# A change to a kernel

A Trainium2 kernel in Tile. Each change is traced through the code before it is run; then its result is given, and at the end why.

## The inputs

From the reference program:

~~~python
kernel_name = 'mk_gnn_preln_d1_gnn_r8_57709c'
_drawn_inputs = setup_inputs
def setup_inputs(seed: int=0):
    np.random.seed(seed)
    _w = jnp.asarray
    def _rec_inputs():
        import jax
        import jax.numpy as jnp
        _gk = jax.random.key(seed)
        x = -0.0003713 + 1 * jax.random.normal(jax.random.fold_in(_gk, 1), (12500, 128), jnp.float32)
        src = jax.random.randint(jax.random.fold_in(_gk, 2), (200000,), 0, 12500, jnp.int32)
        dst = jax.random.randint(jax.random.fold_in(_gk, 3), (200000,), 0, 12500, jnp.int32)
        _o = jnp.argsort(dst, stable=True)
        src = src[_o]
        dst = dst[_o]
        return (x, src, dst)
    x, src, dst = _rec_inputs()
    def _L0_gnn_setup():
        import jax, jax.numpy as jnp
        import numpy as np
        N, E, D, H = (12500, 75000, 128, 512)
        key = jax.random.key(seed)
        ks = jax.random.split(key, 9)
        s = 0.05
        return {'z': jax.random.normal(ks[0], (N, D), dtype=jnp.float32), 'edge_index': jax.random.randint(ks[1], (2, E), 0, N, dtype=jnp.int64), 'Wg': jax.random.normal(ks[2], (D, D), dtype=jnp.float32) * s, 'Ws': jax.random.normal(ks[3], (D, D), dtype=jnp.float32) * s, 'bg': jnp.zeros((D,), dtype=jnp.float32), 'W1': jax.random.normal(ks[4], (D, H), dtype=jnp.float32) * s, 'b1': jnp.zeros((H,), dtype=jnp.float32), 'W2': jax.random.normal(ks[5], (H, H), dtype=jnp.float32) * s, 'b2': jnp.zeros((H,), dtype=jnp.float32), 'W3': jax.random.normal(ks[6], (H, D), dtype=jnp.float32) * s, 'b3': jnp.zeros((D,), dtype=jnp.float32)}
    _L0_gnn_all = _L0_gnn_setup()
    _L0_gnn_in = {k: v for k, v in _L0_gnn_all.items() if k in ('Wg', 'Ws', 'bg', 'W1', 'b1', 'W2', 'b2', 'W3', 'b3')}
    del _L0_gnn_all
    return {'x': x, 'src': src, 'dst': dst, 'L0_gnn_Wg': _L0_gnn_in['Wg'], 'L0_gnn_Ws': _L0_gnn_in['Ws'], 'L0_gnn_bg': _L0_gnn_in['bg'], 'L0_gnn_W1': _L0_gnn_in['W1'], 'L0_gnn_b1': _L0_gnn_in['b1'], 'L0_gnn_W2': _L0_gnn_in['W2'], 'L0_gnn_b2': _L0_gnn_in['b2'], 'L0_gnn_W3': _L0_gnn_in['W3'], 'L0_gnn_b3': _L0_gnn_in['b3']}
def setup_inputs(seed=0):
    import zlib
    import numpy as np
    out = dict(_drawn_inputs(seed))
    spreads = {'L0_gnn_bg': (0.0, 0.1),
     'L0_gnn_b1': (0.0, 0.1),
     'L0_gnn_b2': (0.0, 0.1),
     'L0_gnn_b3': (0.0, 0.1)}
    factors = {}
    for name, (base, spread) in spreads.items():
        noise = np.random.default_rng([zlib.crc32(name.encode()), seed]).standard_normal(out[name].shape)
        drawn = base * np.exp(spread * noise) if base else spread * noise
        out[name] = jnp.asarray(drawn.astype(out[name].dtype))
    for name, factor in factors.items():
        out[name] = (out[name] * factor).astype(out[name].dtype)
    return out
~~~

## The kernel

This version passes the check below. Parts that the changes do not touch are left out, as marked.

~~~python
from contextlib import ExitStack
import concourse.bass as bass
import concourse.tile as tile
from concourse import mybir
from concourse._compat import with_exitstack
F32 = mybir.dt.float32
BF16 = mybir.dt.bfloat16
I32 = mybir.dt.int32
U8 = mybir.dt.uint8
AF = mybir.ActivationFunctionType
ALU = mybir.AluOpType
AX = mybir.AxisListType
PSUM = bass.MemoryType.PSUM
P = 128
EPS = 1e-5
CPR = 16
BLK = 512
PIECE = 10
GRP = 8
NRAW = 10
RAW0 = 256
STEP = 112
AHEAD = 26
LATE, SOON = 28, 14
LEAD = 24
QUICK = 1312
SPREAD = 8
BEHIND = 2
EVERY = 4
AT = 3
SHARES = 75, 90
FROM, ENDS = 30, (1480, 1540)
MARGIN = 28
SUMS_AT, BANK = 1 << 25, 2048
AHEAD_OF_USE = 2
EDGE_BANK = 7
TOGETHER = 4
LOADS = 16
TAB_AT = 17728
WINDOWS = ((0, 144), (1496, 88), (1536, 56), (1552, 40))
W_RAW = 160
W = 24
W_MAX = max(W_RAW, *(w for _, w in WINDOWS))
TILE_EVERY = 14
PAST = 255
MAY_BE_OFF = 240
SEEN = 656
TOLD = 14
EARLY, WINDOW_BUFS = 5, 6
NCOPY = 4
GPIECE = 16
GAHEAD = 3
def windowed(ctx, tc, x, src, dst, Wg, Ws, bg, W1, b1, W2, b2, W3, b3, out, flag):
    nc = tc.nc
    N, D = x.shape
    (E,) = src.shape
    H = W1.shape[1]
    HM = H // P
    NT = -(-N // P)
    NP = NT * P
    ROW = CPR * P
    NROW = -(-E // ROW)
    FULL = E // ROW
    REST = E - FULL * ROW
    NCH = -(-E // P)
    LAST = E - (NCH - 1) * P
    NCOL = NROW * CPR
# ... lines 68 to 71 left out
    def raw(c):
        return RAW0 <= c < RAW1 and (c - RAW0) % STEP < GRP
    def first(w, span=per):
        return (span - w) // 2
    def window(c):
        if raw(c):
            return per * (c - c % GRP) + first(W_RAW, per * GRP), W_RAW
        w = [w for c0, w in WINDOWS if c0 <= c][-1]
        return per * c + first(w), w
    each = E // N
    spans = [(first(W_RAW, per * GRP) - per * GRP, W_RAW + per * GRP), *((first(w) - per, w + per) for _, w in WINDOWS)]
# ... lines 83 to 91 left out
    slots = [c for c in range(AT, NCH, EVERY) if FROM <= c < max(ENDS) and not raw(c)]
    within = [sum(c < end for c in slots) for end in ENDS]
    owed = [0.5] * 3
    for c in slots:
        shares = [n / k * (c < end) for n, k, end in zip(SHARES, within, ENDS)]
        owed = [o + n for o, n in zip(owed, [*shares, 1 - sum(shares)])]
        kind = max(range(3), key=lambda k: owed[k])
# ... lines 99 to 101 left out
    apart = sum(lanes, [])
    blocks, n = [], 0
    for w in [BLK] * (N // BLK - 1) + [BLK // 2] + [P] * 2 + [P - 16]:
        blocks.append((n, w))
        n += w
    blocks.append((n, N - n))
    assert 0 < N - n <= P
    reach = [[] for _ in blocks]
    for c in range(NCH):
        lo, w = window(c)
        for b, (n, m) in enumerate(blocks):
            if lo < n + m and lo + w > n:
                reach[b].append(c)
    across = [[c for c in reach[b] if c in reach[b + 1]] for b in range(len(blocks) - 1)] + [[]]
    inside = [[c for c in cs if c not in across[b] and (b == 0 or c not in across[b - 1])] for b, cs in enumerate(reach)]
    assert all(sum(c in cs for cs in across + inside) == 1 for c in range(NCH))
    def edge_span(b):
        spans = [window(c) for c in across[b]]
        return min(lo for lo, _ in spans), max(lo + w for lo, w in spans)
    CYCLE = BLK // per
    evenly = [b for b in range(len(blocks) - 1) if (b + 1) * BLK == blocks[b + 1][0]]
    edge_from = min((c - CYCLE * b for b in evenly for c in across[b]), default=0)
    edge_long = max((c - CYCLE * b for b in evenly for c in across[b]), default=0) - edge_from + 1
    SPOTS = range(CPR, max(across[evenly[-1]]) // CPR * CPR + CPR)
    def origin(b, at_edge):
        if at_edge:
            return blocks[b + 1][0] - BLK // 2 if b in evenly else edge_span(b)[0]
        return blocks[b][0]
    for b, (n, m) in enumerate(blocks):
        for at_edge, cs in enumerate((inside[b], across[b])):
# ... lines 132 to 135 left out
    dram = ctx.enter_context(tc.tile_pool(name="dram", bufs=1, space=bass.MemoryType.DRAM))
    const = ctx.enter_context(tc.tile_pool(name="const", bufs=1))
    raws = ctx.enter_context(tc.tile_pool(name="raws", bufs=1))
    rows_in = ctx.enter_context(tc.tile_pool(name="rows_in", bufs=AHEAD))
    ps_c = ctx.enter_context(tc.tile_pool(name="ps_c", bufs=1, space=PSUM))
    ps_a = ctx.enter_context(tc.tile_pool(name="ps_a", bufs=2, space=PSUM))
    ps_m = ctx.enter_context(tc.tile_pool(name="ps_m", bufs=4, space=PSUM))
    ps_b = ctx.enter_context(tc.tile_pool(name="ps_b", bufs=1, space=PSUM))
    rsrc = const.tile([P, NRAW, GRP], I32, name="rsrc")
    rdst = const.tile([P, NRAW, GRP], I32, name="rdst")
# ... lines 146 to 149 left out
    setup = tc.tile_pool(name="setup", bufs=1)
    sp = setup.__enter__()
    jp = sp.tile([P, P], I32, name="jp")
    nc.gpsimd.iota(jp, pattern=[[1, P]], base=0, channel_multiplier=-1)
    lane_i = sp.tile([P, W_MAX], I32, name="lane_i")
    nc.gpsimd.iota(lane_i, pattern=[[1, W_MAX]], base=0, channel_multiplier=0)
    chunk_i = sp.tile([NROW, CPR], I32, name="chunk_i")
    nc.gpsimd.iota(chunk_i, pattern=[[1, CPR]], base=0, channel_multiplier=CPR)
    cycle_i = sp.tile([NROW, CPR], I32, name="cycle_i")
    nc.gpsimd.iota(cycle_i, pattern=[[1, CPR]], base=CYCLE - edge_from, channel_multiplier=CPR)
    raw_i = sp.tile([P, NRAW], I32, name="raw_i")
    nc.gpsimd.iota(raw_i, pattern=[[per * STEP, NRAW]], base=window(RAW0)[0], channel_multiplier=0)
    raw_rows = []
    for g in range(NRAW):
        t = raws.tile([P, GRP, D], F32, name=f"raw{g}")
# ... lines 165 to 170 left out
    ident = const.tile([P, P], F32, name="ident")
    nc.vector.tensor_scalar(ident, jp, 0.0, None, op0=ALU.is_equal)
    eps = const.tile([P, 1], F32, name="eps")
    nc.vector.memset(eps, EPS)
    shared = ps_c.tile([P, BLK], F32, name="shared")
# ... lines 176 to 178 left out
    nc.vector.tensor_copy(lane, lane_i)
    def flat(t):
        return t.rearrange("p a b -> p (a b)")
    htab = dram.tile([NP, D], F32, name="htab")
    bytes_at = dram.tile([ahead_of + NROW * ROW + past_end], U8, name="bytes_at")
    tab = const.tile([P, NP], F32, name="tab")
    scol = const.tile([P, NCOL], I32, name="scol")
    places = const.tile([NROW, CPR // EVERY, P], I32, name="places")
    dloc = const.tile([P, NCOL], F32, name="dloc")
    partner = const.tile([P, NROW, CPR // EVERY], F32, name="partner")
    OHS = 5
    oh_bufs = [const.tile([P, GRP, W], F32, name=f"oh{i}") for i in range(OHS)]
    near = const.tile([P, NRAW, GRP], F32, name="near")
    degs = const.tile([P, NT], F32, name="degs")
    found = const.tile([P, NT], F32, name="found")
    firsts = const.tile([NROW, CPR], F32, name="firsts")
    bases = const.tile([NROW, CPR], I32, name="bases")
    spots = const.tile([NROW, CPR], I32, name="spots")
    zeros = const.tile([P, P], BF16, name="zeros")
    nc.vector.memset(zeros, 0.0)
    begins = const.tile([1, NT], I32, name="begins")
    parity = const.tile([P, 2], F32, name="parity")
    for i in range(2):
        nc.vector.tensor_scalar(parity[:, i : i + 1], jp[:, :1], -1.0, float(i * P), op0=ALU.mult, op1=ALU.add)
    def spread(f, k):
        return f[:, :, None].to_broadcast([P, k, D])
    def centre(pool, xt, k, stats, bufs=2):
        nc.vector.tensor_reduce(stats[:, 0], xt, AX.X, ALU.add)
        nc.vector.scalar_tensor_tensor(xt, spread(stats[:, 0], k), -1.0 / D, xt, op0=ALU.mult, op1=ALU.add)
        sq = (pool.tile([P, PIECE, D], F32, name="sq") if bufs > 1 else pool.tile([P, GRP, W_RAW], F32, name="ohr", bufs=1)[:, :, :D])[:, :k]
        if bufs > 1:
            nc.scalar.activation(sq, xt, AF.Square)
        else:
            nc.vector.tensor_tensor(sq, xt, xt, op=ALU.mult)
        nc.vector.tensor_reduce(stats[:, 1], sq, AX.X, ALU.add)
    def factors(stats):
        nc.scalar.activation(stats[:, 1], stats[:, 1], AF.Sqrt, bias=eps, scale=1.0 / D)
        nc.vector.reciprocal(stats[:, 1], stats[:, 1])
    def scale(h, xt, k, stats):
        nc.vector.scalar_tensor_tensor(h, xt, 0.0, spread(stats[:, 1], k), op0=ALU.max, op1=ALU.mult)
    with tc.tile_pool(name="ln", bufs=2) as ln:
        def indices(name, a, pad, keep):
            r = sp.tile([NROW, ROW], I32, name="idx_raw")
# ... lines 222 to 233 left out
            else:
                r8 = sp.tile([NROW, ROW], U8, name="r8")
# ... lines 236 to 238 left out
                past = sp.tile([1, max(ahead_of, past_end)], U8, name="past")
# ... lines 240 to 242 left out
            rf = sp.tile([NROW, ROW], F32, name="idx_f")
            nc.vector.tensor_copy(rf, r)
            if name == "dst":
                by_chunk = rf.rearrange("r (q p) -> r q p", p=P)
                nc.vector.tensor_copy(firsts, by_chunk[:, :, 0])
                base = sp.tile([NROW, CPR], F32, name="base")
# ... lines 249 to 252 left out
                for shift, span, add in (
                    (BLK, 2 * BLK, SUMS_AT + BANK), (BLK // 2, BLK, SUMS_AT + EDGE_BANK * BANK)
                ):
                    i = sp.tile([NROW, CPR], I32, name=f"in_bank{len(in_bank)}")
                    nc.vector.tensor_scalar(i, base, float(shift), None, op0=ALU.add)
                    nc.vector.tensor_scalar(i, i, span - 1, None, op0=ALU.bitwise_and)
                    f = sp.tile([NROW, CPR], F32, name=f"in_bank_f{len(in_bank)}")
# ... lines 260 to 263 left out
                at_edge = sp.tile([NROW, CPR], F32, name="at_edge")
# ... lines 265 to 268 left out
                nc.vector.tensor_tensor(
                    by_chunk, by_chunk, base[:, :, None].to_broadcast([NROW, CPR, P]), op=ALU.subtract
                )
            for q0 in range(0, CPR, 4):
                p = ps_m.tile([P, 4, P], F32, name="pm")
                for q in range(4):
                    nc.tensor.transpose(p[:, q, :NROW], rf[:, (q0 + q) * P : (q0 + q + 1) * P], ident[:NROW, :NROW])
                keep(q0, p[:, :, :NROW].rearrange("p q r -> p r q"))
            if name == "dst":
                firsts_of = sp.tile([NROW, CPR // EVERY, P], F32, name="firsts_of")
                nc.vector.memset(firsts_of[:, :, : P // 2], -1.0)
                nc.vector.tensor_copy(firsts_of[:, :, P // 2 :], by_chunk[:, AT::EVERY, : P // 2])
                p = ps_m.tile([P, 4, P], F32, name="pm")
                for q in range(CPR // EVERY):
                    nc.tensor.transpose(p[:, q, :NROW], firsts_of[:, q, :], ident[:NROW, :NROW])
                nc.vector.tensor_copy(partner, p[:, : CPR // EVERY, :NROW].rearrange("p q r -> p r q"))
        def by_row(t):
            return t.rearrange("p (r q) -> p r q", q=CPR)
        def keep_src(q0, p):
            nc.vector.tensor_copy(by_row(scol)[:, :, q0 : q0 + 4], p)
        def keep_dst(q0, p):
            nc.vector.tensor_copy(by_row(dloc)[:, :, q0 : q0 + 4], p)
        pieces = [(0, 4), (4, PIECE - 4)] + [(t, min(PIECE, NT - t)) for t in range(PIECE, NT, PIECE)]
        for i, (t0, k) in enumerate(pieces):
            xt = ln.tile([P, PIECE, D], F32, name="xt", bufs=3)
            whole = min(N - t0 * P, k * P) // P
            rest = min(N - t0 * P, k * P) - whole * P
            if rest:
                nc.vector.memset(xt[:, whole, :], 0.0)
            nc.sync.dma_start(xt[:, :whole, :], x[t0 * P : (t0 + whole) * P, :].rearrange("(t p) d -> p t d", p=P))
            if rest:
                nc.sync.dma_start(xt[:rest, whole, :], x[(t0 + whole) * P : N, :])
            if i == 1:
                indices("src", src, 0, keep_src)
            stats = ps_a.tile([P, BLK], F32, name="agg")[:, : 2 * k].rearrange("p (s t) -> p s t", s=2)
# ... lines 304 to 306 left out
            h = ln.tile([P, PIECE, D], F32, name="h", bufs=2)
            scale(h[:, :k], xt, k, stats)
            nc.sync.dma_start(htab[t0 * P : (t0 + k) * P, :].rearrange("(t p) d -> p t d", p=P), h[:, :k])
            for a in range(0, k, 4):
                n = min(4, k - a)
                p = ps_m.tile([P, 4, P], F32, name="pm")
                for t in range(n):
                    nc.tensor.transpose(p[:, t, :], h[:, a + t, :], ident)
                nc.scalar.copy(tab[:, (t0 + a) * P : (t0 + a + n) * P], p[:, :n, :].rearrange("p t n -> p (t n)"))
        number = sp.tile([NROW, CPR], F32, name="number")
        nc.vector.tensor_copy(number, chunk_i)
        lo, hi, more = (sp.tile([NROW, CPR], F32, name=n) for n in ("lo", "hi", "more"))
# ... lines 319 to 325 left out
        nc.vector.tensor_scalar(lo, lo, 0.0, None, op0=ALU.max)
        nc.vector.tensor_scalar(hi, hi, float(N - W), None, op0=ALU.min)
        indices("dst", dst, pad_dst, keep_dst)
        steps = dloc[:, RAW0:RAW1].rearrange("p (u k) -> p u k", k=STEP)
        nc.vector.tensor_copy(near, steps[:, :, :GRP])
        nc.vector.tensor_tensor(
            steps[:, :, :GRP], rdst, raw_i[:, :, None].to_broadcast([P, NRAW, GRP]), op=ALU.subtract
        )
    setup.__exit__(None, None, None)
    wg = const.tile([P, D], F32, name="wg")
    nc.scalar.dma_start(wg, Wg)
    ws = const.tile([P, D], F32, name="ws")
    nc.scalar.dma_start(ws, Ws)
    w1 = const.tile([P, H], F32, name="w1")
    nc.scalar.dma_start(w1, W1)
    w2 = const.tile([P, HM, H], F32, name="w2")
    nc.scalar.dma_start(w2, W2.rearrange("(k p) f -> p k f", p=P))
    w3 = const.tile([P, HM, D], F32, name="w3")
    nc.scalar.dma_start(w3, W3.rearrange("(k p) f -> p k f", p=P))
    bgc = const.tile([P, 1], F32, name="bgc")
    nc.scalar.dma_start(bgc, bg.rearrange("(p o) -> p o", o=1))
    b1c = const.tile([P, HM], F32, name="b1c")
    b2c = const.tile([P, HM], F32, name="b2c")
    for m in range(HM):
        nc.scalar.dma_start(b1c[:, m : m + 1], b1[m * P : (m + 1) * P].rearrange("(p o) -> p o", o=1))
        nc.scalar.dma_start(b2c[:, m : m + 1], b2[m * P : (m + 1) * P].rearrange("(p o) -> p o", o=1))
    b3c = const.tile([P, 1], F32, name="b3c")
    nc.scalar.dma_start(b3c, b3.rearrange("(p o) -> p o", o=1))
    first_only = const.tile([P, 2], F32, name="first_only")
    nc.vector.memset(first_only[:, :1], -1.0)
    nc.vector.memset(first_only[:, 1:], 0.0)
    both_first = const.tile([P, 2], F32, name="both_first")
    nc.vector.memset(both_first[:, :1], 1.0)
    nc.vector.memset(both_first[:, 1:], 0.0)
    ident_ones = const.tile([P, 1], F32, name="ident_ones")
    nc.vector.memset(ident_ones, 1.0)
    ed = ctx.enter_context(tc.tile_pool(name="ed", bufs=3))
    ml = ctx.enter_context(tc.tile_pool(name="ml", bufs=2))
    rows_t, ohs, acc = {}, {}, {}
    class pe:
        def matmul(*a, **k):
            tc.keep_in_program_order(nc.tensor.matmul(*a, **k))
        def transpose(*a, **k):
            tc.keep_in_program_order(nc.tensor.transpose(*a, **k))
    def sp_dma(*a):
        tc.keep_in_program_order(nc.sync.dma_start(*a))
    def gather(c):
        r = rows_in.tile([P, D], F32, name="rows")
        nc.gpsimd.indirect_dma_start(
            out=r, out_offset=None, in_=htab,
            in_offset=bass.IndirectOffsetOnAxis(ap=scol[:, c : c + 1], axis=0),
        )
        rows_t[c] = r
    def offsets(lane, c, p0):
        r, q = divmod(c, CPR)
        kind = (mybir.EngineType.Activation, mybir.EngineType.DVE)[lane]
        loads, vs = nc.values_load_multi_w_load_instructions(
            places[r : r + 1, q // EVERY, p0 : p0 + LOADS], engines=[kind], min_val=TAB_AT,
            max_val=TAB_AT + (N - 1) * 4,
            skip_runtime_bounds_check_because="src holds rows of x, as the indirect DMAs take it to",
        )
        for ld in loads:
            if lane and last:
                tc.add_manual_dep(
# ... lines 390 to 393 left out
        vs = [v.with_bounds(min_val=TAB_AT, max_val=TAB_AT + (N - 1) * 4, guaranteed_mod_val=0, out_of_modulus=4) for v in vs]
        return enumerate(vs, p0)
    columns, last = {}, []
    def two(lane, c, p0):
        by_pair = columns[c].rearrange("p (t i) -> p i t", t=2)
        at_v = dict(offsets(lane, c, p0))
        for p in range(p0, p0 + LOADS, 2):
            a, b = (tab[:, bass.ds((at_v[q] - TAB_AT) // 4, 1)] for q in (p, p + 1))
            yield p, by_pair[:, p // 2], a, b
    def column_copies():
        for c in lanes[0]:
            columns[c] = ed.tile([P, P], F32, name="cols1", bufs=4)
            for p0 in range(0, P, LOADS):
                for p, to, a, b in two(0, c, p0):
                    act.activation(to, both_first, AF.Identity, bias=b, scale=a)
                    if (p + 2) % TOGETHER == 0:
                        yield
    def column_pairs():
        for c in lanes[1]:
            columns[c] = ed.tile([P, P], F32, name="cols2", bufs=6)
            for p0 in range(0, P, LOADS):
                for p, to, a, b in two(1, c, p0):
                    last[:] = [tc.keep_in_program_order(nc.vector.scalar_tensor_tensor(
                        to, first_only, a, b.to_broadcast([P, 2]), op0=ALU.mult, op1=ALU.subtract
                    ))]
                yield
    def turn(c):
        pt, both = ps_m.tile([P, 4, P], F32, name="pm"), columns.pop(c)
        pe.transpose(pt[:, 0, :], both, ident)
        r = ed.tile([P, D], F32, name="turned", bufs=6)
        act.activation(r, pt[:, 0, :], AF.Copy, scale=-1.0 if c in lanes[0] else 1.0)
        rows_t[c] = r
    class act:
        def activation(*a, **k):
            tc.keep_in_program_order(nc.scalar.activation(*a, **k))
        def copy(*a):
            tc.keep_in_program_order(nc.scalar.copy(*a))
    def raw_stats(i):
        return stats_raw[:, :, i * GRP : (i + 1) * GRP]
    def raw_scaled(i):
        h = raw_rows[i]
        scale(h, h, GRP, raw_stats(i))
        for j in range(GRP):
            rows_t[RAW0 + i * STEP + j] = h[:, j]
    nearby, newest = {}, []
    def onehot(g):
        k = min(GRP, NCH - g * GRP)
        is_raw = raw(g * GRP)
        w = W_RAW if is_raw else W
        oh = ed.tile([P, GRP, W_RAW], F32, name="ohr", bufs=1) if is_raw else oh_bufs[g % OHS]
        newest[:] = [nc.vector.tensor_tensor(
            oh[:, :k, :w], lane[:, None, :w].to_broadcast([P, k, w]),
            dloc[:, g * GRP : g * GRP + k][:, :, None].to_broadcast([P, k, w]), op=ALU.is_equal,
        )]
        for c in range(g * GRP, g * GRP + k):
            if c in lanes[0] or c in lanes[1]:
                r, q = divmod(c, CPR)
                nc.vector.scalar_tensor_tensor(
                    oh[:, c % GRP, :W], lane[:, :W], partner[:, r, q // EVERY : q // EVERY + 1], oh[:, c % GRP, :W],
# ... lines 453 to 455 left out
    def told_begins():
        less = flat(ed.tile([P, GRP, W_RAW], F32, name="ohr", bufs=1)).bitcast(U8)
        less = less[:NROW, : NT * CPR].rearrange("r (t q) -> r t q", q=CPR)
        nc.vector.scalar_tensor_tensor(
            less, firsts[:, None, :].to_broadcast([NROW, NT, CPR]), 1.0 / P,
            lane[:NROW, :NT, None].to_broadcast([NROW, NT, CPR]), op0=ALU.mult, op1=ALU.is_lt,
        )
        many = degs[:NROW, :]
        nc.vector.tensor_reduce(many, less, AX.X, ALU.add)
        p = flat(ps_m.tile([P, 4, P], F32, name="pm"))
        pe.matmul(p[:1, :NT], ident_ones[:NROW], many, start=True, stop=True)
        nc.vector.tensor_scalar(begins, p[:1, :NT], float(P), float(ahead_of - P - MAY_BE_OFF), op0=ALU.mult, op1=ALU.add)
    told = {}
    def seen(t):
# ... lines 470 to 478 left out
        w = ed.tile([P, SEEN], U8, name="nearby", bufs=WINDOW_BUFS)
        at_v = bytes_at[bass.ds(told.pop(t), (P - 1) * each + SEEN)]
        sp_dma(w, bass.AP(tensor=at_v.tensor, offset=at_v.offset, ap=[[each, P], [1, SEEN]]))
        nearby[t] = w
    def tallied(t):
# ... lines 484 to 487 left out
        if newest:
            tc.add_manual_dep(
# ... lines 490 to 496 left out
    def checked():
# ... lines 498 to 501 left out
        ext = const.tile([P, 2, k], F32, name="ext")
        nc.vector.memset(ext, 0.0)
        for i, (part, w) in enumerate(parts):
# ... lines 505 to 510 left out
        worst = const.tile([P, 2], F32, name="worst")
# ... lines 512 to 514 left out
    def outside(worst):
        k = N - (NT - 1) * P
        nc.vector.tensor_reduce(worst[:, 1:], found[:, : NT - 1], AX.X, ALU.add)
        nc.vector.tensor_tensor(worst[:k, 1:], worst[:k, 1:], found[:k, NT - 1 :], op=ALU.add)
        p = flat(ps_m.tile([P, 4, P], F32, name="pm"))
        pe.matmul(p[:1, :2], ident_ones, worst, start=True, stop=True)
        missed = const.tile([1, 1], F32, name="missed")
        nc.vector.tensor_scalar(missed, p[:1, 1:2], float(E), None, op0=ALU.not_equal)
        nc.vector.tensor_tensor(flag, p[:1, :1], missed, op=ALU.max)
    rds = {}
    def count(b):
        n, m = blocks[b]
        t0, t1 = n // P, -(-(n + m) // P)
        dg = flat(ps_m.tile([P, 4, P], F32, name="pm"))
        for t in range(t0, t1):
            pe.transpose(dg[:, (t - t0) * P : (t - t0 + 1) * P], degs[:, t : t + 1].to_broadcast([P, P]), ident)
        rd = ml.tile([P, BLK], F32, name="rd", bufs=2)
        act.copy(rd[:, :m], dg[:, n - t0 * P : n - t0 * P + m])
        rds[b] = rd
    edge = {}
    places_of = {}
    def fetch(c):
        r, q = divmod(c, CPR)
        k = next((i for i in range(q, CPR) if raw(r * CPR + i) or r * CPR + i == NCH), CPR)
        least, most = (SUMS_AT, SUMS_AT + 8 * BANK - 4) if c in SPOTS else (0, N - W)
        loads, vs = nc.values_load_multi_w_load_instructions(
            (spots if c in SPOTS else bases)[r : r + 1, q:k], engines=[mybir.EngineType.PE], min_val=least, max_val=most,
            skip_runtime_bounds_check_because="brought between its ends on VectorE",
        )
        for ld in loads:
            tc.keep_in_program_order(ld)
        places_of.update(enumerate(vs, c))
    def fetch_ahead(c):
        for d in range(1, AHEAD_OF_USE + 1):
            if c + d < NCH and not raw(c + d) and c + d not in places_of:
                fetch(c + d)
                return
    def place(c, b, at_edge, a0, a1):
        o = origin(b, at_edge)
        lo, w = window(c)
        if raw(c):
            return slice(max(lo, a0) - o, min(lo + w, a1) - o), slice(max(lo, a0) - lo, min(lo + w, a1) - lo)
        if c not in places_of:
            fetch(c)
        most = min(lo + w, a1) - W
        least = min(max(lo, a0), most)
        at_v = places_of.pop(c)
        if c in SPOTS:
            first_at = SUMS_AT + BANK * (EDGE_BANK if at_edge else 2 - b % 2)
            at_v = at_v.with_bounds(
                min_val=first_at + 4 * (least - o), max_val=first_at + 4 * (most - o), guaranteed_mod_val=0, out_of_modulus=4
            )
            return bass.ds((at_v - first_at) // 4, W), slice(0, W)
        return bass.ds(at_v.with_bounds(min_val=least, max_val=most) - o, W), slice(0, W)
    def cleared(pool, name, w, at=0):
        t = pool.tile([P, BLK], F32, name=name)
        pe.matmul(
            t[:, at : at + w], zeros, zeros[:, :1].to_broadcast([P, w]), start=True, stop=False, skip_group_check=True
        )
        return t
    def add(c):
        rows, oh = rows_t.pop(c), ohs[c // GRP][:, c % GRP]
        b = min(b for b, cs in enumerate(reach) if c in cs)
        n, m = blocks[b]
        if c in across[b]:
            e0, e1 = edge_span(b)
            if c == across[b][0]:
                edge[b] = cleared(ps_b, "edge", e1 - e0, e0 - origin(b, True))
            to, of = place(c, b, True, e0, e1)
            pe.matmul(
                edge[b][:, to], rows, oh[:, of], start=False, stop=(c == across[b][-1]), skip_group_check=True
            )
            if c == across[b][-1]:
                sums = ed.tile([P, 288], F32, name="sums", bufs=4)
                e = e0 - origin(b, True)
                act.copy(sums[:, : e1 - e0], edge.pop(b)[:, e : e + e1 - e0])
                edges[b] = sums
            return
        if b not in acc:
            acc[b] = cleared(ps_a, "agg", m)
        to, of = place(c, b, False, n, n + m)
        pe.matmul(
            acc[b][:, to], rows, oh[:, of], start=False, stop=(c == inside[b][-1]), skip_group_check=True
        )
    edges = {}
    def merged(b, mT):
        n, m = blocks[b]
        rd = rds.pop(b)
        parts = []
        if inside[b]:
            spans = [window(c) for c in inside[b]]
            parts.append((max(min(lo for lo, _ in spans), n), min(max(lo + w for lo, w in spans), n + m), acc[b], n))
        for e in (b - 1, b):
            if e >= 0 and across[e]:
                e0, e1 = edge_span(e)
                parts.append((max(e0, n), min(e1, n + m), edges[e], e0))
        cuts = sorted({a for a0, a1, _, _ in parts for a in (a0, a1)})
        for a0, a1 in zip(cuts, cuts[1:]):
# ... lines 613 to 618 left out
            nc.vector.tensor_tensor(out, s, rd[:, a0 - n : a1 - n], op=ALU.mult)
    xss, stores = {}, []
    def own_part(b):
        n0, n = blocks[b]
        whole = n // P
        if n == BLK:
            xb = ml.tile([P, BLK // P, D], F32, name="xb")
        else:
            xb = ml.tile([P, -(-n // P), D], F32, name=f"xs{b}", bufs=1)
        if whole:
            sp_dma(xb[:, :whole, :], x[n0 : n0 + whole * P, :].rearrange("(t p) d -> p t d", p=P))
        if n > whole * P:
            sp_dma(xb[: n - whole * P, whole, :], x[n0 + whole * P : n0 + n, :])
        xss[b] = xb
    mTs, h0s, h1s, h2s, h3s = {}, {}, {}, {}, {}
    def costs(b):
        n = blocks[b][1]
        return n, 4 * (n / 2400 + 0.003), 0.5 + n / 1200 + (BEHIND if at < lanes[0][-1] else 0)
    def wide(b):
        return (P, 2) if blocks[b][1] <= P else (BLK, 1)
    def mean(b):
        n, mm, hop = costs(b)
        yield 0, 0
        size, bufs = wide(b)
        mTs[b] = ml.tile([P, size], F32, name=f"mT_{size}", bufs=bufs)
        merged(b, mTs[b])
    def part0(b):
        n, mm, hop = costs(b)
        n0 = blocks[b][0]
        yield mm, 0
        p0 = flat(ps_m.tile([P, 4, P], F32, name="pm"))
        pe.matmul(p0[:, :n], ws, tab[:, n0 : n0 + n], start=True, stop=False)
        yield mm, n / 90
        pe.matmul(p0[:, :n], wg, mTs.pop(b)[:, :n], start=False, stop=True)
        size, bufs = wide(b)
        h0s[b] = ml.tile([P, size], F32, name=f"h0_{size}", bufs=bufs)
        act.activation(h0s[b][:, :n], p0[:, :n], AF.Relu, bias=bgc)
    def part1(b, spread):
        n, mm, hop = costs(b)
        size, bufs = wide(b)
        h0, h1s[b] = h0s.pop(b), ml.tile([P, HM, size], F32, name=f"h1_{size}", bufs=bufs)
        for m in range(HM):
            if spread and m > 1:
                yield 0, 0
            yield mm, hop if m == 0 else 0
            p1 = flat(ps_m.tile([P, 4, P], F32, name="pm"))
            pe.matmul(p1[:, :n], w1[:, m * P : (m + 1) * P], h0[:, :n], start=True, stop=True)
            act.activation(h1s[b][:, m, :n], p1[:, :n], AF.Tanh, bias=b1c[:, m : m + 1])
    def part2(b):
        n, mm, hop = costs(b)
        size, bufs = wide(b)
        if n == BLK:
            own_part(b)
        h1, h2s[b] = h1s.pop(b), ml.tile([P, HM, size], F32, name=f"h2_{size}", bufs=bufs)
        for m in range(HM):
            p2 = flat(ps_m.tile([P, 4, P], F32, name="pm"))
            for kk in range(HM):
                yield mm, hop if m == 0 and kk == HM - 1 else 0
                pe.matmul(
                    p2[:, :n], w2[:, kk, m * P : (m + 1) * P], h1[:, kk, :n], start=(kk == 0), stop=(kk == HM - 1)
                )
            act.activation(h2s[b][:, m, :n], p2[:, :n], AF.Tanh, bias=b2c[:, m : m + 1])
    def part3(b):
        n, mm, hop = costs(b)
        h2 = h2s.pop(b)
        p3 = flat(ps_m.tile([P, 4, P], F32, name="pm"))
        for kk in range(HM):
            yield mm, hop if kk == HM - 1 else 0
            pe.matmul(p3[:, :n], w3[:, kk, :], h2[:, kk, :n], start=(kk == 0), stop=(kk == HM - 1))
        size, bufs = wide(b)
        h3s[b] = ml.tile([P, size], F32, name=f"h3_{size}", bufs=bufs)
        act.activation(h3s[b][:, :n], p3[:, :n], AF.Identity, bias=b3c)
    def part4(b):
        n0, (n, mm, hop) = blocks[b][0], costs(b)
        k, whole = -(-n // P), n // P
        rest = n - whole * P
        xb, h3 = xss.pop(b), h3s.pop(b)
        yield k * 0.25, hop
        po = ps_m.tile([P, BLK // P, P], F32, name="pm")
        for t in range(k):
            r = min(P, n - t * P)
            pe.matmul(po[:r, t, :], h3[:, t * P : t * P + r], ident, start=True, stop=True, skip_group_check=True)
        o = ml.tile([P, BLK // P, D], F32, name="o")
        if whole:
            nc.vector.tensor_tensor(o[:, :whole], po[:, :whole], xb[:, :whole], op=ALU.add)
            stores.append((at, out[n0 : n0 + whole * P, :].rearrange("(t p) d -> p t d", p=P), o[:, :whole, :]))
        if rest:
            nc.vector.tensor_tensor(o[:rest, whole], po[:rest, whole], xb[:rest, whole], op=ALU.add)
            stores.append((at, out[n0 + whole * P : n0 + n, :], o[:rest, whole, :]))
    def one_by_one(*parts):
        for part in parts:
            yield from part()
    def layers(b, prev, older):
        part = lambda f, *a: lambda: f(*a)
        of = lambda block, *parts: [] if block is None else [part(f, block) for f in parts]
        if reach[b][-1] + LEAD < QUICK:
            return one_by_one(
                part(mean, b), *of(older, part3), part(part0, b), *of(prev, part2), *of(older, part4),
                part(part1, b, True),
            )
        return one_by_one(
            *of(older, part3), *of(prev, part2), *of(older, part4), *of(prev, part3, part4),
            part(mean, b), part(part0, b), part(part1, b, False), *of(b, part2, part3, part4),
        )
    order = [c for c in range(NCH) if not raw(c) and c not in apart]
    def load_times(lane):
        use = [sum(o < c for o in order) for c in lanes[lane]]
        if not use:
            return
        step = (use[-1] - use[0]) // max(1, len(use) - 1)
        use = [max(FROM - 46 + MARGIN, use[0] - step), *use]
        some = LOADS if lane else TOGETHER
        for i in range(len(lanes[lane])):
            for k in range(P // some):
                yield max(FROM - 30, use[i] + (use[i + 1] - use[i]) * k * some // P - (MARGIN + GRP if lane else MARGIN))
    loading = [
        (loads, list(load_times(i))) for i, loads in enumerate((column_copies(), column_pairs()))
# ... lines 736 to 740 left out
    def store(upto):
        while stores and stores[0][0] <= upto:
            sp_dma(*stores.pop(0)[1:])
    def soonest():
        two = work[: 2 if len(work) > 1 and work[1][3] < work[0][3] and work[0][4] else 1]
        return min(two, key=lambda w: max(w[2], now), default=None)
    def go_on(w):
        nonlocal now
        if w:
            now = max(now, w[2]) + w[1]
            w[1:4] = *next(w[0], (None, 0)), w[3] + 1
            w[2] += now
            if w[1] is None:
                work.remove(w)
# ... lines 755 to 760 left out
    for c in range(NCH):
        g = c // GRP
        at = c
        store(c - (SOON if c >= QUICK else LATE))
        if c % GRP == 0 and g + 2 < ngrp:
            onehot(g + 2)
# ... lines 767 to 774 left out
        if c % (GRP // 2) == 0 and g + 2 < ngrp:
            copies, times = loading[1]
            while times and times[0] <= behind:
                times.pop(0)
                next(copies, 0)
        while c % GRP == GRP // 2 and counted < len(blocks) and reach[counted][-1] // GRP <= g + (c >= QUICK):
            count(counted)
            counted += 1
# ... lines 783 to 785 left out
        if not raw(c) and c not in apart:
            behind += 1
            copies, times = loading[0]
            while times and times[0] <= behind:
                times.pop(0)
                next(copies, 0)
            while turns and turns[0][0] <= behind:
                turn(turns.pop(0)[1])
        if c >= QUICK:
            there = 7.5 + 1.251 * (NRAW * GRP + order.index(c)) if c not in apart else 0
            if c == QUICK:
                now = there - SPREAD
            while soonest() and max(now, soonest()[2]) < there:
                go_on(soonest())
            now = max(now, there) + 0.27
        add(c)
        lead = LEAD if c < QUICK else 2
        if done < len(blocks) and (c - lead if across[done] else c) >= reach[done][-1]:
            quick = reach[done][-1] + LEAD >= QUICK
            prev, older = (i if i >= 0 and reach[i][-1] + LEAD < QUICK else None for i in (done - 1, done - 2))
            older = None if quick and prev is None else older
            work.append([layers(done, prev, older), 0, 0, 0, quick and blocks[done][1] <= P])
            done += 1
        if c % TILE_EVERY == 1 and c // TILE_EVERY < NT:
# ... lines 810 to 812 left out
            if c // TILE_EVERY + EARLY < NT:
                seen(c // TILE_EVERY + EARLY)
        if c < QUICK:
            if c % 2 == 0:
                go_on(work[0] if work else None)
                fetch_ahead(c)
        if c == QUICK:
# ... lines 820 to 825 left out
def general(ctx, tc, x, src, dst, Wg, Ws, bg, W1, b1, W2, b2, W3, b3, out):
    nc = tc.nc
    N, D = x.shape
    (E,) = src.shape
    H = W1.shape[1]
    HM = H // P
    assert D == P and H % P == 0
    NT = -(-N // P)
    NP = NT * P
    TAIL = N - (NT - 1) * P
    NR = NP + P
    ROW = CPR * P
    NROW = -(-E // ROW)
    FULL = E // ROW
    REST = E - FULL * ROW
    NGROUP = -(-E // (NCOPY * P))
    assert NROW <= P and NT <= P and TAIL < P and REST
    dram = ctx.enter_context(tc.tile_pool(name="g_dram", bufs=1, space=bass.MemoryType.DRAM))
    const = ctx.enter_context(tc.tile_pool(name="g_const", bufs=1))
    keep = ctx.enter_context(tc.tile_pool(name="g_keep", bufs=1))
    htab = dram.tile([NP, D], F32, name="htab")
    agg = [dram.tile([NR, D], F32, name=f"agg{j}") for j in range(NCOPY)]
    jp = const.tile([P, P], I32, name="jp")
    nc.gpsimd.iota(jp, pattern=[[1, P]], base=0, channel_multiplier=-1)
    ident = const.tile([P, P], F32, name="ident")
    nc.vector.tensor_scalar(ident, jp, 0.0, None, op0=ALU.is_equal)
    before = const.tile([P, P], F32, name="before")
    nc.vector.tensor_scalar(before, jp, 0.0, None, op0=ALU.is_lt)
    lane_i = const.tile([P, P], I32, name="lane_i")
    nc.gpsimd.iota(lane_i, pattern=[[1, P]], base=0, channel_multiplier=0)
    lane = const.tile([P, P], BF16, name="lane")
    nc.vector.tensor_copy(lane, lane_i)
    spare_i = const.tile([P, 1], I32, name="spare_i")
    nc.gpsimd.iota(spare_i, pattern=[[1, 1]], base=NP, channel_multiplier=1)
    spare = const.tile([P, 1], F32, name="spare")
    nc.vector.tensor_copy(spare, spare_i)
    eps = const.tile([P, 1], F32, name="eps")
# ... lines 863 to 865 left out
    for i, (t0, nt) in enumerate(pieces):
        xt = keep.tile([P, nt, D], F32, name=f"x{i}")
        rows = min(N - t0 * P, nt * P)
# ... lines 869 to 875 left out
    cols_pool = tc.tile_pool(name="g_cols", bufs=1)
    cols = cols_pool.__enter__()
    setup = tc.tile_pool(name="g_setup", bufs=1)
    sp = setup.__enter__()
    raw = {}
    for name, a, pad in (("src", src, 0), ("dst", dst, N)):
        r = sp.tile([NROW, ROW], I32, name=f"{name}_raw")
# ... lines 883 to 889 left out
    wg = const.tile([P, D], F32, name="wg")
    nc.scalar.dma_start(wg, Wg)
    ws = const.tile([P, D], F32, name="ws")
    nc.scalar.dma_start(ws, Ws)
    w1 = const.tile([P, H], F32, name="w1")
    nc.scalar.dma_start(w1, W1)
    w2 = const.tile([P, HM, H], F32, name="w2")
    nc.scalar.dma_start(w2, W2.rearrange("(k p) f -> p k f", p=P))
    w3 = const.tile([P, HM, D], F32, name="w3")
    nc.scalar.dma_start(w3, W3.rearrange("(k p) f -> p k f", p=P))
    bgc = const.tile([P, 1], F32, name="bgc")
    nc.scalar.dma_start(bgc, bg.rearrange("(p o) -> p o", o=1))
    b1c = const.tile([P, HM], F32, name="b1c")
    b2c = const.tile([P, HM], F32, name="b2c")
# ... lines 904 to 906 left out
    b3r = const.tile([P, D], F32, name="b3r")
    nc.scalar.dma_start(b3r, bass.AP(tensor=b3.tensor, offset=b3.offset, ap=[[0, P], [1, D]]))
    ZC = NR * D // P // 9
    zero = sp.tile([P, ZC], F32, name="zero")
    nc.gpsimd.memset(zero, 0.0)
    for j in range(NCOPY):
        flat = agg[j].rearrange("(p r) d -> p (r d)", p=P)
# ... lines 914 to 916 left out
    NCOL = NROW * CPR
    dcol = cols.tile([P, NROW, CPR], F32, name="dcol")
    scol = cols.tile([P, NROW, CPR], I32, name="scol")
    ps_tr = tc.tile_pool(name="g_ps_tr", bufs=2, space=PSUM)
    pst = ps_tr.__enter__()
    for name, col in (("src", scol), ("dst", dcol)):
        rf = sp.tile([NROW, ROW], F32, name=f"{name}_f", tag="rf")
        nc.vector.tensor_copy(rf, raw[name])
        for q0 in range(0, CPR, 4):
            p = pst.tile([P, 4, P], F32, name="tr")
# ... lines 927 to 931 left out
    to_spare = cols.tile([P, NCOL], F32, name="to_spare")
    nc.vector.tensor_scalar(to_spare, dcol, -1.0, spare, op0=ALU.mult, op1=ALU.add)
    dint = sp.tile([P, NCOL], I32, name="dint")
    nc.vector.tensor_copy(dint, dcol)
    part = sp.tile([P, NCOL], I32, name="part")
    nc.vector.tensor_scalar(part, dint, P - 1, None, op0=ALU.bitwise_and)
    dlow = cols.tile([P, NCOL], BF16, name="dlow")
    nc.vector.tensor_copy(dlow, part)
    part2 = sp.tile([P, NCOL], I32, name="part2", tag="part")
    nc.vector.tensor_scalar(part2, dint, 7, None, op0=ALU.logical_shift_right)
    dhigh = cols.tile([P, NCOL], BF16, name="dhigh")
    nc.vector.tensor_copy(dhigh, part2)
    hT = []
    with tc.tile_pool(name="g_ln", bufs=2) as ln:
        for i, (t0, nt) in enumerate(pieces):
            st = ln.tile([P, GPIECE, 6], F32, name="st")
            mv = ln.tile([P, GPIECE, 2], F32, name="mv")
# ... lines 949 to 951 left out
            rstd = ln.tile([P, GPIECE], F32, name="rstd")
            shift = ln.tile([P, GPIECE], F32, name="shift")
# ... lines 954 to 958 left out
            h = ln.tile([P, GPIECE, D], F32, name="h")
# ... lines 960 to 964 left out
            ht = keep.tile([P, nt * P], F32, name=f"hT{i}")
            for a in range(0, nt, 4):
                k = min(4, nt - a)
                p = pst.tile([P, 4, P], F32, name="tr")
# ... lines 969 to 977 left out
    rdeg = keep.tile([P, NT], F32, name="rdeg")
    G = NCOPY
    with (
        tc.tile_pool(name="g_ed", bufs=2) as ed,
        tc.tile_pool(name="g_ed_in", bufs=GAHEAD + 1) as ed_in,
        tc.tile_pool(name="g_ps_b", bufs=2, space=PSUM) as ps_b,
        tc.tile_pool(name="g_ps_s", bufs=2, space=PSUM) as ps_s,
        tc.tile_pool(name="g_ps_d", bufs=1, space=PSUM) as ps_d,
    ):
        deg = ps_d.tile([P, NT], F32, name="deg")
        def gather(g):
            rows = ed_in.tile([P, G, D], F32, name="rows")
            for j in range(G):
                c = g * G + j
                nc.gpsimd.indirect_dma_start(
                    out=rows[:, j, :], out_offset=None, in_=htab,
                    in_offset=bass.IndirectOffsetOnAxis(ap=scol[:, c : c + 1], axis=0),
                )
            return rows
        def add(g, rows):
            cs = slice(g * G, (g + 1) * G)
            across = ps_b.tile([P, G, P], F32, name="across")
# ... lines 1000 to 1002 left out
            same = ed.tile([P, G, P], F32, name="same")
# ... lines 1004 to 1006 left out
            dup = ed.tile([P, G, P], F32, name="dup")
            nc.vector.tensor_tensor(dup, same, before[:, None, :].to_broadcast([P, G, P]), op=ALU.mult)
            cnt = ed.tile([P, G], F32, name="cnt")
            nc.vector.tensor_reduce(cnt, dup, AX.X, ALU.add)
            off = ed.tile([P, G], F32, name="off")
            nc.vector.scalar_tensor_tensor(off, cnt, 0.0, to_spare[:, cs], op0=ALU.is_gt, op1=ALU.mult)
            idx = ed.tile([P, G], I32, name="idx", bufs=4)
            nc.vector.tensor_tensor(idx, off, dcol[:, cs], op=ALU.add)
            sums = ps_s.tile([P, G, D], F32, name="sums")
            for j in range(G):
                nc.tensor.matmul(sums[:, j, :], same[:, j, :], rows[:, j, :], start=True, stop=True)
            sums_sb = ed.tile([P, G, D], F32, name="sums_sb", bufs=4)
# ... lines 1019 to 1024 left out
            low = ed.tile([P, G, P], BF16, name="low")
# ... lines 1026 to 1029 left out
            high = ed.tile([P, G, NT], BF16, name="high")
# ... lines 1031 to 1047 left out
    with (
        tc.tile_pool(name="g_ml_in", bufs=3) as ml_in,
        tc.tile_pool(name="g_ml", bufs=2) as ml,
        tc.tile_pool(name="g_ps_t", bufs=2, space=PSUM) as ps_t,
        tc.tile_pool(name="g_ps_m", bufs=4, space=PSUM) as ps_m,
        tc.tile_pool(name="g_ps_o", bufs=2, space=PSUM) as ps_o,
    ):
        for t0 in range(0, NT, 4):
# ... lines 1056 to 1058 left out
            parts = ml_in.tile([P, NCOPY, 4, D], F32, name="parts")
# ... lines 1060 to 1064 left out
            mean = ml.tile([P, 4, D], F32, name="mean")
            nc.vector.tensor_tensor(mean[:, :k], parts[:, 0, :k], parts[:, 1, :k], op=ALU.add)
            other = ml.tile([P, 4, D], F32, name="other")
# ... lines 1068 to 1072 left out
            pt = ps_t.tile([P, 4, P], F32, name="pt")
            for t in range(k):
                nc.tensor.transpose(pt[:, t, :], mean[:, t, :], ident)
            mT = ml.tile([P, 4 * P], F32, name="mT")
            nc.vector.tensor_copy(mT[:, :n], pt[:, :k, :].rearrange("p t n -> p (t n)"))
            p0 = ps_m.tile([P, 4 * P], F32, name="pm")
            nc.tensor.matmul(p0[:, :n], ws, hT[i][:, a * P : a * P + n], start=True, stop=False)
            nc.tensor.matmul(p0[:, :n], wg, mT[:, :n], start=False, stop=True)
            h0 = ml.tile([P, 4 * P], F32, name="h0")
            nc.scalar.activation(h0[:, :n], p0[:, :n], AF.Relu, bias=bgc)
            h1 = ml.tile([P, HM, 4 * P], F32, name="h1")
            for m in range(HM):
                p1 = ps_m.tile([P, 4 * P], F32, name="pm")
                nc.tensor.matmul(p1[:, :n], w1[:, m * P : (m + 1) * P], h0[:, :n], start=True, stop=True)
                nc.scalar.activation(h1[:, m, :n], p1[:, :n], AF.Tanh, bias=b1c[:, m : m + 1])
            h2 = ml.tile([P, HM, 4 * P], F32, name="h2")
            for m in range(HM):
                p2 = ps_m.tile([P, 4 * P], F32, name="pm")
# ... lines 1091 to 1096 left out
            po = ps_o.tile([P, 4, D], F32, name="po")
# ... lines 1098 to 1103 left out
            o = ml.tile([P, 4, D], F32, name="o")
# ... lines 1105 to 1112 left out
def gnn_kernel(ctx: ExitStack, tc: tile.TileContext, *args):
    nc = tc.nc
    keep = ctx.enter_context(tc.tile_pool(name="flags", bufs=1))
    flag = keep.tile([1, 1], I32, name="flag")
    with ExitStack() as inner:
        windowed(inner, tc, *args, flag)
    outside = nc.values_load(flag, min_val=0, max_val=P)
    with tc.If(outside > 0):
        with ExitStack() as inner:
            general(inner, tc, *args)
_INS = [
# ... lines 1124 to 1126 left out
_OUTS = [((12500, 128), "float32")]
def kernel(**inputs):
# ... lines 1129 to 1135 left out
    for name in _INS:
        a = _np.ascontiguousarray(inputs[name])
        arrays[f"in_{name}_dram"] = a
        args.append(nc.dram_tensor(f"in_{name}_dram", a.shape, _mybir.dt.from_np(a.dtype), kind="ExternalInput").ap())
    for i, (shape, dtype) in enumerate(_OUTS):
        dt = _mybir.dt.from_np(_np.dtype(dtype))
        args.append(nc.dram_tensor(f"out_{i}_dram", shape, dt, kind="ExternalOutput").ap())
# ... lines 1143 to 1148 left out
~~~

## The check

Each version is built for the chip and then run in the instruction-level simulator with its race detector on. The run must end, and the outputs must be finite and agree with the reference within bounds. A version can fail by a data race, a semaphore race, a deadlock, NaN or inf, wrong values, a read of memory that it has not written, or a refusal by the build. The simulator fills memory that was never written with NaN and refuses most reads of bytes that still belong to an earlier tile. Tile gives a tile its slot at its first write; tiles of one tag take their slots in the order in which the code first writes them, while other ready work may be reordered; a deadlock over slots is found when the kernel is built.

## Change 1, to the kernel above

~~~diff
--- before.py
+++ after.py
@@ -28,7 +28,7 @@
 BEHIND = 2
 EVERY = 4
 AT = 3
-SHARES = 75, 90
+SHARES = 74, 90
 FROM, ENDS = 30, (1480, 1540)
 MARGIN = 28
 SUMS_AT, BANK = 1 << 25, 2048
@@ -349,8 +349,8 @@
     for m in range(HM):
         nc.scalar.dma_start(b1c[:, m : m + 1], b1[m * P : (m + 1) * P].rearrange("(p o) -> p o", o=1))
         nc.scalar.dma_start(b2c[:, m : m + 1], b2[m * P : (m + 1) * P].rearrange("(p o) -> p o", o=1))
-    b3c = const.tile([P, 1], F32, name="b3c")
-    nc.scalar.dma_start(b3c, b3.rearrange("(p o) -> p o", o=1))
+    b3r = const.tile([P, D], F32, name="b3r")
+    nc.scalar.dma_start(b3r, bass.AP(tensor=b3.tensor, offset=b3.offset, ap=[[0, P], [1, D]]))
     first_only = const.tile([P, 2], F32, name="first_only")
     nc.vector.memset(first_only[:, :1], -1.0)
     nc.vector.memset(first_only[:, 1:], 0.0)
@@ -630,7 +630,7 @@
         if n > whole * P:
             sp_dma(xb[: n - whole * P, whole, :], x[n0 + whole * P : n0 + n, :])
         xss[b] = xb
-    mTs, h0s, h1s, h2s, h3s = {}, {}, {}, {}, {}
+    mTs, h0s, h1s, h2s = {}, {}, {}, {}
     def costs(b):
         n = blocks[b][1]
         return n, 4 * (n / 2400 + 0.003), 0.5 + n / 1200 + (BEHIND if at < lanes[0][-1] else 0)
@@ -679,25 +679,23 @@
                 )
             act.activation(h2s[b][:, m, :n], p2[:, :n], AF.Tanh, bias=b2c[:, m : m + 1])
     def part3(b):
-        n, mm, hop = costs(b)
-        h2 = h2s.pop(b)
-        p3 = flat(ps_m.tile([P, 4, P], F32, name="pm"))
-        for kk in range(HM):
-            yield mm, hop if kk == HM - 1 else 0
-            pe.matmul(p3[:, :n], w3[:, kk, :], h2[:, kk, :n], start=(kk == 0), stop=(kk == HM - 1))
-        size, bufs = wide(b)
-        h3s[b] = ml.tile([P, size], F32, name=f"h3_{size}", bufs=bufs)
-        act.activation(h3s[b][:, :n], p3[:, :n], AF.Identity, bias=b3c)
+        xb, k = xss[b], -(-blocks[b][1] // P)
+        yield 0, 0
+        nc.vector.tensor_tensor(xb[:, :k], xb[:, :k], b3r[:, None, :].to_broadcast([P, k, D]), op=ALU.add)
     def part4(b):
         n0, (n, mm, hop) = blocks[b][0], costs(b)
         k, whole = -(-n // P), n // P
         rest = n - whole * P
-        xb, h3 = xss.pop(b), h3s.pop(b)
-        yield k * 0.25, hop
+        xb, h2 = xss.pop(b), h2s.pop(b)
         po = ps_m.tile([P, BLK // P, P], F32, name="pm")
-        for t in range(k):
-            r = min(P, n - t * P)
-            pe.matmul(po[:r, t, :], h3[:, t * P : t * P + r], ident, start=True, stop=True, skip_group_check=True)
+        for kk in range(HM):
+            yield k * 0.3, hop if kk == HM - 1 else 0
+            for t in range(k):
+                r = min(P, n - t * P)
+                pe.matmul(
+                    po[:r, t, :], h2[:, kk, t * P : t * P + r], w3[:, kk, :],
+                    start=(kk == 0 and t == 0), stop=(kk == HM - 1), skip_group_check=True,
+                )
         o = ml.tile([P, BLK // P, D], F32, name="o")
         if whole:
             nc.vector.tensor_tensor(o[:, :whole], po[:, :whole], xb[:, :whole], op=ALU.add)
@@ -705,6 +703,8 @@
         if rest:
             nc.vector.tensor_tensor(o[:rest, whole], po[:rest, whole], xb[:rest, whole], op=ALU.add)
             stores.append((at, out[n0 + whole * P : n0 + n, :], o[:rest, whole, :]))
+    def late(b):
+        return reach[b][-1] + LEAD >= QUICK
     def one_by_one(*parts):
         for part in parts:
             yield from part()
~~~

### Trace

1. The diff, in order.
 - `SHARES = 74, 90`: one ScalarE column chunk fewer; it feeds `owed`, `lanes[0]`, `order`.
 - `b3c` [128,1] becomes `b3r` [128,128] F32 in `const`, loaded with a partition step of 0.
 - `h3s` goes, and with it the tags `h3_512` and `h3_128` in `ml`.
 - `part3`: its four matmuls, its `pm` tile and the Identity activation go; a VectorE add of `b3r` into `xb` in place comes.
 - `part4`: pops `h2s`, and multiplies `h2` by `w3` straight into `po` (tag `pm`), with a new start flag.
 - `late(b)`: a new function. No printed line calls it, and `layers` has no hunk.

2. SHARES. `shares = [n / k * (c < end) ...]` gives 74/k and 90/k, and the remainder goes to the third kind. `load_times(0)` and `column_copies()` both walk `lanes[0]`, with 128/4 = 32 yields per chunk, so their counts still match. The lines that build `lanes` are left out in part. On the printed lines only the length of a list moves.

3. `b3r`. Destination [128,128], source `[[0, P], [1, D]]` over 128 floats of `b3`: each element of the destination is named once and the source repeats, which the Trainium skill's DMA page allows. The queue is `nc.scalar`, with no cast. The DMA writes all 128 partitions before `part3` reads `b3r[:, None, :]`. Growth is 512 bytes per partition, against the removed `h3_512` at 2048 bytes. This closes.

4. Shapes in `part4`. Stationary `h2[:, kk, t*P : t*P+r]` is [128, r] and moving `w3[:, kk, :]` is [128,128], so the output is [r,128] in `po[:r, t, :]`. That is sum over kk of h2.T @ w3, already node-major, so the removed multiplication by `ident` is not needed. Bias and x come from `xb`. The arithmetic is right.

5. Start flags: does one start for four groups in a bank lose sums? `po` is [128,4,128] F32 = 2048 bytes, one bank. The order is kk=0: t=0 (start), 1, 2, 3; then kk=1 without start. The PSUM page of the Trainium skill says that `first_mm` clears the bits of the whole bank on the quadrants written, and that a matmul without it overwrites where the bit is clear. At t=0, kk=0 a 512-wide block writes all four quadrants, so t=1..3 overwrite; kk=1..3 then add. For the 112- and 100-wide blocks, t=0 is the only t and covers four quadrants. Correct for every block.

6. Does `xss[b]` exist when `part3` begins? For 512-wide blocks `part2` calls `own_part(b)`, and `part2` comes before `part3` in both branches of `layers`. For narrower blocks the call is not among the printed lines; the old `part4` needed it too, but one part later. The late order puts `part2, part3, part4` of one block together, and no printed line decides more.

7. Which rows does the new add read? The blocks are 23 of 512 (to 11776), then 256 (to 12032), 128 and 128 (to 12288), 112 (to 12400), and 100. For the 112-wide block whole = 0: `own_part` makes `xs26` as [128,1,128] and loads only `xb[:112, 0, :]`. The add in `part3` covers `xb[:, :1]` on all 128 partitions, so partitions 112–127 are read with no printed writer. The 100-wide block has the same at 100–127. The output uses `[:rest]` only, so values are not spoiled, but the read itself is of bytes never written under that tile. This is a real fault, met when the simulator reaches the last blocks.

8. Life of `h2`. `wide(b)` returns `(BLK, 1)` for a 512-wide block, so `h2_512` has one slot. Before, `part3(older)` was the last reader of `h2`. Now the last reader is `part4(older)`.

9. Order of the parts in the early branch of `layers`: mean(b), part3(older), part0(b), part2(prev), part4(older), part1(b). First trips by hand:
 - b=0: no prev, no older; it makes h0 and h1 of 0.
 - b=1: prev=0. `part2(0)` writes `h2[0]`, taking the only slot of `h2_512`.
 - b=2: prev=1, older=0. `part3(0)` now only adds the bias. `part2(1)` makes `h2[1]` with tag `h2_512`; then `part4(0)` reads `h2[0]`.
 So the first write of `h2[1]` waits for the release of `h2[0]`, which waits for matmuls written after it.

10. Could PE pass ahead and read `h2[0]` in time? `pe.matmul` is under `tc.keep_in_program_order`, so the 16 matmuls of `part2(1)` come first on PE. They fill four tiles of tag `pm`, one per m, each to be drained by `act.activation(h2s[b][:, m, :n], p2[:, :n], AF.Tanh, ...)`. The first of those activations needs the `h2_512` slot, so none can run. `ps_m` has `bufs=4`. The next tile of the tag, `po` of `part4(0)` or any `pm` tile of `turn` or `count` between, is a fifth and needs p2 of m=0 released.

11. The circle: activation m=0 of `part2(1)` waits for the slot of `h2[0]`; its release waits for the matmuls of `part4(0)`; their `po` waits for a `pm` slot; that slot waits for activation m=0 of `part2(1)`. Tiles of one tag are first written in code order, so `po` cannot take a slot ahead of the p2 tiles. Other `pm` users in between only make the slots scarcer. ScalarE order through `act` also puts later copies behind the stuck activation.

12. Is there an escape in `xb` or the late branch? `xb` has two slots: `own_part(1)` takes the second while `xb` of 0 lives, so that one closes. In the late branch `part3(older), part2(prev), part4(older)` stands in the same order, so the same circle recurs when both exist. The added `late` changes no order, being called from nowhere printed.

13. Before the change, `part3(0)` held the four matmuls that read `h2[0]` and came ahead of `part2(1)`, so the slot was free in time. Moving that reader into `part4` is what closes the circle.

14. Weighing. The slot circle of steps 9–11 arises at b=2, with every order fixed by program order or by the tag, so it does not depend on the schedule. It is found when the kernel is built. The unwritten rows of step 7 would be met only in a run, near its end, so they rank second. The forecast is a deadlock over `h2_512` and `pm`, reported by the build.

Verdict before the run: it deadlocks (chance of passing: 3 in 100).

### Result

The version deadlocked.

~~~text
DeadlockException: Deadlock detected!
Tile pm_13353 (needed by I-13405, InstMatmult from kernel.py::367) is waiting for a slot of tag 'pm' (without tag= or offset=, a tile's tag is its name) of pool 'ps_m' (bufs=4); all of that tag's slots are held by pm_12594, pm_13004, pm_13067, pm_13289.
Tile rows_13570 (needed by I-13573, InstDMACopy from kernel.py::374) is waiting for a slot of tag 'rows' (without tag= or offset=, a tile's tag is its name) of pool 'rows_in' (bufs=26); all of that tag's slots are held by rows_12115, rows_12159, rows_12245, rows_12255, rows_12272, rows_12435, rows_12445, rows_12452, rows_12503, rows_12595, rows_12604, rows_12649, rows_12782, rows_12825, rows_12834, rows_12912, rows_13005, rows_13014, rows_13059, rows_13195, rows_13238, rows_13247, rows_13295, rows_13354, rows_13396, rows_13406.
Tile h2_512_12593 (needed by I-13003, InstActivation from kernel.py::428) is waiting for a slot of tag 'h2_512' (without tag= or offset=, a tile's tag is its name) of pool 'ml' (bufs=1); all of that tag's slots are held by h2_512_9564.
Tile nearby_15242 (needed by I-15243, InstDMACopy from kernel.py::371) is waiting for a slot of tag 'nearby' (without tag= or offset=, a tile's tag is its name) of pool 'ed' (bufs=6); all of that tag's slots are held by nearby_11570, nearby_12253, nearby_12918, nearby_13623, nearby_13875, nearby_14591.
If the tiles on a line above must be live at the same time, raise bufs= for their tag or give some of them another tag.
  line 1143, in kernel: with _tile.TileContext(nc) as tc:
~~~

## Trying a fix

Steps 9–11 found it: h2_512_12593, wanted by activation I-13003, waits for h2_512_9564; pm_13353 finds all four pm slots held. Waiting rows and nearby tiles follow. A repair must emit part4(older) before part2(prev), adding no buffers. Step 7's unwritten rows need mending too.

~~~diff
--- before.py
+++ after.py
@@ -680,7 +680,13 @@
             act.activation(h2s[b][:, m, :n], p2[:, :n], AF.Tanh, bias=b2c[:, m : m + 1])
     def part3(b):
-        xb, k = xss[b], -(-blocks[b][1] // P)
+        whole, rest = divmod(blocks[b][1], P)
         yield 0, 0
-        nc.vector.tensor_tensor(xb[:, :k], xb[:, :k], b3r[:, None, :].to_broadcast([P, k, D]), op=ALU.add)
+        xb = xss[b]
+        if whole:
+            nc.vector.tensor_tensor(
+                xb[:, :whole], xb[:, :whole], b3r[:, None, :].to_broadcast([P, whole, D]), op=ALU.add
+            )
+        if rest:
+            nc.vector.tensor_tensor(xb[:rest, whole], xb[:rest, whole], b3r[:rest], op=ALU.add)
     def part4(b):
         n0, (n, mm, hop) = blocks[b][0], costs(b)
@@ -714,9 +720,9 @@
         if reach[b][-1] + LEAD < QUICK:
             return one_by_one(
-                part(mean, b), *of(older, part3), part(part0, b), *of(prev, part2), *of(older, part4),
+                part(mean, b), *of(older, part3), part(part0, b), *of(older, part4), *of(prev, part2),
                 part(part1, b, True),
             )
         return one_by_one(
-            *of(older, part3), *of(prev, part2), *of(older, part4), *of(prev, part3, part4),
+            *of(older, part3, part4), *of(prev, part2, part3, part4),
             part(mean, b), part(part0, b), part(part1, b, False), *of(b, part2, part3, part4),
         )
~~~

With part4(older) first, every reader of the old h2 precedes the next h2's first write on PE, in both branches, and the pm tiles can drain. The split add touches only loaded rows of the 112- and 100-wide blocks. No tile is added and an early trip keeps its 30 yields. The main risk is another slot circle near the end, through o, pm and the stores, which the first deadlock hid; passing is likelier. Chance of passing: 77 in 100.

The patched version passed the check.

The run confirms that the patched version, which was not run on a chip, is free of the ring and cures the fault for the check. The split add was not tested alone. "must emit" is too strong: by the code a second `h2_512` slot, 8192 bytes per partition, would also break this ring; it was not tried, and no run shows that SBUF has the room. "on PE" is wrong for the write: `act.activation` fills `h2` on ScalarE. The patch gives up having `part2(prev)` between `part3(older)` and `part4(older)`.

## Why change 1 failed

The rule comes from the code and the check's text: with one slot for a tag, the last read of the old tile must not stand behind work on the same in-order engine that waits, directly or through other slots, for the new tile. Before the change, `part3(older)` held that read and `layers` wrote it ahead of `part2(prev)`; `h3`, under a tag of its own, carried the result on to `part4`.

On a chip. The build stops while the instructions are being ordered, so no program exists and nothing reaches a chip.

The trace in hindsight. Steps 8, 9 and 11 decide the case and hold. The message confirms both tags; that it happens at b=2 is likely but not named by it. It does not bear out that all four holders are `p2` tiles or that the waiter is `po`: `pm_13004` directly follows I-13003, and the spacing of the numbers fits `pm_12594`, `pm_13004` and `pm_13353` as `p2` of m=0, 1 and 2, with `pm_13067` and `pm_13289` likely other `pm` users of the kind step 10 allows for. On that reading PE stops at the first matmul of `p2` of m=2, and its program order, ahead of any wait of `po` for a slot, holds back the matmuls of `part4(older)`; the rest of the ring is as in step 11. Step 2's last sentence is too narrow: `owed` picks the kind of each chunk, so another share can also change which chunks stand in each list; the patched version keeps `SHARES = 74, 90` and passes. Step 6 rested, for the narrower blocks, on an unprinted call of `own_part`. The patched version reads `xss[b]` after the yield of `part3` and passes, so the entry is there by then. Step 7's read of `xb` rows 112 to 127 and 100 to 127 was never reached in the failing version; the patched version lacks it, adding `b3r[:rest]` to `xb[:rest, whole]`.

To carry over. When a change moves the last read of a tile into a later part of an interleaved schedule, count the tiles of its tag that the parts written between allocate. If they are more than the tag's other slots, and with one slot a single tile is enough, follow which in-order engine and which further slots the old reader needs.
